# A change to a kernel

A Trainium2 kernel in raw Bass. Each change is traced through the code before it is run; then its result is given, and at the end why.

## The inputs

From the reference program:

~~~python
kernel_name = 'mk_adaln_d2_jaxref_r8_ca90e5'
~~~

The reference program's inputs, by name, type and shape:

~~~text
L0_attn_hidden_states: float32 [8, 256, 128]
L0_attn_Wq: float32 [128, 128]
L0_attn_bq: float32 [128]
L0_attn_Wv: float32 [128, 128]
L0_attn_bv: float32 [128]
L0_attn_anomaly_matrix: float32 [128, 128]
L0_ffn_router_w: float32 [128, 8]
L0_ffn_router_b: float32 [8]
L0_ffn_sw1: float32 [128, 256]
L0_ffn_sb1: float32 [256]
L0_ffn_sw2: float32 [256, 128]
L0_ffn_sb2: float32 [128]
L0_ffn_rw1: float32 [8, 128, 256]
L0_ffn_rb1: float32 [8, 256]
L0_ffn_rw2: float32 [8, 256, 128]
L0_ffn_rb2: float32 [8, 128]
L0_c: float32 [8, 128]
L0_wmod: float32 [128, 768]
L1_attn_Wq: float32 [128, 128]
L1_attn_bq: float32 [128]
L1_attn_Wk: float32 [128, 128]
L1_attn_bk: float32 [128]
L1_attn_Wv: float32 [128, 128]
L1_attn_bv: float32 [128]
L1_attn_temperature: float32 [16, 1, 1]
L1_ffn_gate_w: float32 [8, 128]
L1_ffn_w_gate: float32 [8, 128, 176]
L1_ffn_w_up: float32 [8, 128, 176]
L1_ffn_w_down: float32 [8, 176, 128]
L1_ffn_sw_gate: float32 [128, 176]
L1_ffn_sw_up: float32 [128, 176]
L1_ffn_sw_down: float32 [176, 128]
L1_ffn_shared_gate_w: float32 [1, 128]
L1_c: float32 [8, 128]
L1_wmod: float32 [128, 768]
~~~

## The kernel

This version passes the check below. Parts that the changes do not touch are left out, as marked.

~~~python
from contextlib import ExitStack
import concourse.bass as bass
from concourse import mybir
D = 128
B, S = 8, 256
TOK = B * S
NT = TOK // D
TPB = S // D
NP = B // 2
TPP = NT // NP
PT = TOK // NP
E = 8
H0 = 256
C0 = H0 // D
H1 = 176
F1 = (E + 1) * H1
C1 = -(-F1 // D)
FP = C1 * D
HEADS, DH = 16, 8
HPG = 4
NG = B * HEADS // HPG
GPB = HEADS // HPG
GPP = NG // NP
GT = HPG * DH * 2
KVR = 4
LAG = 4
GR = 4
STEPS0 = (E + 1) * C0
EPS = 1e-5
def two_block_adaln(nc, a, out, scratch):
    fp32, fp32r = mybir.dt.float32, mybir.dt.float32r
    bf16, u32 = mybir.dt.bfloat16, mybir.dt.uint32
    ACT, ALU, AX = mybir.ActivationFunctionType, mybir.AluOpType, mybir.AxisListType
    with ExitStack() as ctx:
        def sb(name, shape, dt=fp32):
            return ctx.enter_context(nc.sbuf_tensor(name, shape, dt))
        def sem(name):
            return ctx.enter_context(nc.semaphore(name))
        X = sb("X", [128, NT, D])
        SC = sb("SC", [128, NT, D])
        AO = SC
        XT = sb("XT", [128, TOK])
        XH = sb("XH", [128, 2, PT], fp32r)
        XL = sb("XL", [128, 2, PT], fp32r)
        qT = sb("qT", [128, TOK])
        with ExitStack() as early:
            def sb_early(name, shape, dt=fp32):
                return early.enter_context(nc.sbuf_tensor(name, shape, dt))
            PR = sb_early("PR", [128, NT, S])
            PRT = sb_early("PRT", [128, B, TPB, S])
            tqT = sb_early("tqT", [128, TOK])
            V = sb_early("V", [128, NT, D])
# ... lines 53 to 55 left out
        EX = sb("EX", [128, 3, HPG, 2 * S])
        VS = sb("VS", [128, 2, GPP, S], fp32r)
        KS = sb("KS", [128, 2, GPP, S], fp32r)
        HH = tqT
        ident = sb("ident", [128, 128])
        ones = sb("ones", [128, 128])
        iota = sb("iota", [128, E])
        yT = sb("yT", [128, 2, PT])
        tmp = sb("tmp", [128, 4, PT])
        hidf = tmp[:, 2:4, :]
        hidf0 = tmp
        with ExitStack() as first:
            stage0 = first.enter_context(nc.sbuf_tensor("stage0", [128, 2 * STEPS0 * D], fp32))
        with ExitStack() as between:
            EX3 = between.enter_context(nc.sbuf_tensor("EX3", [128, HPG, 2 * S], fp32))
        hidh = sb("hidh", [128, 3, PT], fp32r)
        hidl = sb("hidl", [128, 3, PT], fp32r)
        O = sb("O", [128, 2, GPB, S])
        def ex1(g, j):
            r = (g + 1) % 4
            return EX[:, r, j, :] if r < 3 else EX3[:, j, :]
        stage1 = tmp[:, :, :].rearrange("p r n -> p (r n)")[:, 0:FP]
        b0q = sb("b0q", [128, 1])
        rw0 = sb("rw0", [128, E]); rb0 = sb("rb0", [128, E])
        ub0 = sb("ub0", [128, E + 1, C0]); sb2 = sb("sb2", [128, 1])
        db0 = sb("db0", [128, D])
        w1q = sb("w1q", [128, D]); w1vk = sb("w1vk", [128, 2 * D]); b1q = sb("b1q", [128, 1])
        b1v = sb("b1v", [128, D]); b1kt = sb("b1kt", [128, 2, D])
        temp = sb("temp", [128, 2])
        rw1 = sb("rw1", [128, E + 1])
        WH = sb("WH", [128, 3 * FP], fp32r)
        WL = sb("WL", [128, 3 * FP], fp32r)
        wmod = sb("wmod", [128, 2, 6 * D])
        act_out = wmod[:, :, :].rearrange("p l n -> p (l n)").rearrange("p (r n) -> p r n", r=3)
        cT = sb("cT", [128, 2, B]); scT = sb("scT", [128, 2, B])
        G = sb("G", [128, GR, PT])
# ... lines 92 to 102 left out
        RP = 2 * TPP
# ... lines 104 to 107 left out
        W = sb("W", [128, RP, E + 1]); res = sb("res", [128, RP, E + 1])
        WT = sb("WT", [128, 2, PT])
        kvf = sb("kvf", [128, 2, 2, D])
        b1k = kvf[:, 0, 0, :]
        kvs = sb("kvs", [128, KVR, 4, D], fp32r)
        nm1 = sb("nm1", [128, 4, HPG, 2]); Z1 = sb("Z1", [128, 4, HPG, 2])
        rz1 = sb("rz1", [128, 4, HPG, 2])
        qs4 = sb("qs4", [128, 2, HPG, 2, HPG, DH])
        P = ctx.enter_context(nc.psum_tensor("P", [128, 8, PT], fp32))
        names = ["ld_c", "ld_i", "ld_mod0", "ld_mod1", "ld_b", "ld_w0", "ld_v0", "ld_up0", "ld_down0", "ld_w1", "ld_r1", "silu_done",
# ... lines 118 to 142 left out
        def per_partition(v, n):
            return v.rearrange("(p n) -> p n", n=n)
        def tiles(p):
            return range(TPP * p, TPP * p + TPP)
        def half(p):
            return slice(TPP * (p % 2), TPP * (p % 2) + TPP)
        def summed(n):
            return min(n, NP) * STEPS0 + max(n - NP, 0) * C1
        def cols(p):
            return slice(PT * p, PT * p + PT)
        def block0(i):
            return (i + E * C0) % STEPS0
        def experts_of(n):
            i = n % C1
            rows = range(i * D, i * D + D)
            return sorted({min(r // H1, E) for r in rows})
        def gate_loads(q):
            return 1 if q < NP * E else len(experts_of(q - NP * E))
        def gates_loaded(q):
            return 16 * sum(gate_loads(m) for m in range(q % GR, q + 1, GR))
        def gates_used(q):
            return C0 * (q + 1) if q < NP * E else NP * E * C0 + q - NP * E + 1
        N_LD = {"ld_c": 3, "ld_i": 1, "ld_mod0": 1, "ld_mod1": 1, "ld_b": 7, "ld_w0": 3, "ld_v0": 2, "ld_up0": 2, "ld_down0": 2, "ld_w1": 6, "ld_r1": 2}
        @block.sync
        def _(sp):
            def load(dst, src, name):
                sp.dma_start(dst, src).then_inc(s[name], 16)
            def load_x(p):
                sp.dma_start(X[:, TPP * p:TPP * p + TPP, :],
                             a["x"].rearrange("(t p) d -> p t d", p=128)[:, TPP * p:TPP * p + TPP, :]
                             ).then_inc(ld_x[p], 16)
# ... lines 174 to 217 left out
            def load_experts_1(w):
                sp.wait_ge(s["zeroed"], w + 1)
                if w < 2:
                    routed, shared = (("L1_ffn_w_gate", "L1_ffn_sw_gate"), ("L1_ffn_w_up", "L1_ffn_sw_up"))[w]
                    sp.dma_start(stage1[:, 0:E * H1].rearrange("p (e i) -> p e i", e=E),
                                 a[routed].rearrange("e d i -> d e i")).then_inc(s["stage_loaded"], 16)
                    sp.dma_start(stage1[:, E * H1:F1], a[shared]).then_inc(s["stage_loaded"], 16)
                else:
                    n = E * H1 // D
                    down = stage1.rearrange("p (c d) -> p c d", d=D)
                    sp.dma_start(down[:, 0:n, :],
                                 a["L1_ffn_w_down"].rearrange("e i d -> (e i) d").rearrange("(c p) d -> p c d", p=128)
                                 ).then_inc(s["stage_loaded"], 16)
                    sp.dma_start(down[:, n, :], a["L1_ffn_sw_down"][0:D, :]).then_inc(s["stage_loaded"], 16)
                    sp.dma_start(down[0:H1 - D, n + 1, :], a["L1_ffn_sw_down"][D:H1, :]
                                 ).then_inc(s["stage_loaded"], 16)
            def gates_store(n):
                sp.wait_ge(s["wt_sb"], n + 1)
                sp.dma_start(scratch["gw"][n, 0:E + n // NP, :], WT[0:E + n // NP, n % 2, :]).then_inc(gw_out, 16)
# ... lines 237 to 255 left out
            def kv_store(p, part=None):
                for t in tiles(p) if part is None else tiles(p)[2 * part:2 * part + 2]:
                    sp.wait_ge(s["kvs_ready"], t + 1)
                    sp.dma_start(scratch["kv"][:, t * D:(t + 1) * D, :].rearrange("o p c -> p o c"),
                                 kvs[:, t % KVR, :, :].bitcast(fp32)).then_inc(kv_out[t % KVR], 16)
            def kv_load(p, heads=range(HPG)):
                for r in range(KVR):
                    sp.wait_ge(kv_out[r], 16 * TPP * (p + 1) // KVR)
                if p >= 2:
                    sp.wait_ge(s["s1_ps"], HPG * GPP * (p - 1))
                for j in heads:
                    for dst, parts in ((VS, (0, 1, 0)), (KS, (2, 2, 3))):
                        for n, o in enumerate(parts):
                            src = scratch["kv"][o, cols(p), :].rearrange(
                                "(g j d h) c -> j d g (h c)", j=HPG, d=DH, h=2)[j]
                            sp.dma_start(dst[32 * j + DH * n:32 * j + DH * n + DH, p % 2, :, :].bitcast(fp32), src
                                         ).then_inc(kv_in[p], 16)
            def attention_out(b):
                sp.wait_ge(s["o1_ready"], GPB * (b + 1))
                for j in range(HPG):
                    dst = scratch["ao"][b * S:(b + 1) * S, :].rearrange(
                        "(g j d h) c -> j d g (h c)", j=HPG, d=DH, h=2)[j]
                    sp.dma_start(dst, O[32 * j:32 * j + DH, b % 2, :, :]).then_inc(ao_out[b], 16)
                sp.wait_ge(ao_out[b], 16 * HPG)
                sp.dma_start(AO[:, TPB * b:TPB * b + TPB, :],
                             scratch["ao"][b * S:(b + 1) * S, :].rearrange("(t p) c -> p t c", p=128)
                             ).then_inc(ao_in[b], 16)
            def store_rows(p):
                sp.wait_ge(s["z_read"], NP + p + 1)
                sp.dma_start(out.rearrange("(t p) d -> p t d", p=128)[:, TPP * p:TPP * p + TPP, :],
                             X[:, TPP * p:TPP * p + TPP, :]).then_inc(stored, 16)
# ... lines 287 to 291 left out
                    gate_load(p * E + e)
                    if p >= 2 and e == GR + 1:
                        kv_store(p - 2, 1)
                    if p >= 2 and e > GR + 1:
                        kv_load(p - 2, [2 * (e - GR - 2), 2 * (e - GR - 2) + 1])
                if p + 1 < NP:
                    gates_store(p + 1)
                    for e in range(GR):
                        gate_load((p + 1) * E + e)
                if p >= 1:
                    kv_store(p - 1, 0)
            kv_store(2, 1)
            load_experts_1(0)
            attention_out(0)
            kv_load(2)
            load_experts_1(1)
            attention_out(1)
            attention_out(2)
            kv_store(3)
            kv_load(3)
            attention_out(3)
            load_experts_1(2)
            attention_out(B - 4)
            attention_out(B - 3)
            gates_store(NP)
            for n in range(GR):
                gate_load(NP * E + n)
            attention_out(B - 2)
            attention_out(B - 1)
            for n in range(GR, NP * C1):
                p, i = divmod(n, C1)
                if p == 0 and i == 9:
# ... lines 324 to 332 left out
        def _(pool):
            nc.gpsimd.memset(ones[:, :], 1.0).then_inc(s["pool_const"], 1)
            nc.gpsimd.memset(mhalf[:, :], -0.5).then_inc(s["pool_const"], 1)
            nc.gpsimd.memset(phalf[:, :], 0.5).then_inc(s["pool_const"], 1)
# ... lines 337 to 339 left out
            def root(k, p):
                pool.wait_ge(s[f"ve_ready{k}"], p + 1)
                ts = slice(TPP * p, TPP * p + TPP)
                nc.gpsimd.tensor_tensor(rstd[:, k, ts], ve[:, k, ts], mhalf[:, 0:TPP], ALU.pow
                                        ).then_inc(s[f"rstd_ready{k}"], 1)
            def norm(p):
                pool.wait_ge(s["ss_ready"], p + 1)
                ts = slice(TPP * p, TPP * p + TPP)
                nc.gpsimd.tensor_tensor(nrm[:, ts], ss[:, ts], phalf[:, 0:TPP], ALU.pow
                                        ).then_inc(s["nrm_ready"], 1)
            def add_attention0(b):
                pool.wait_ge(s["c0_read"], b + 1)
                ts = slice(TPB * b, TPB * b + TPB)
                nc.gpsimd.tensor_tensor(X[:, ts, :], X[:, ts, :], ctmp[:, b % 2, :, :], ALU.add
                                        ).then_inc(s["x0_ready"], 1)
            def low_input(l, p):
                n = NP * l + p
                pool.wait_ge(s["xh_ready"], n + 1)
                nc.gpsimd.tensor_tensor(XL[:, p % 2, :], XT[:, cols(p)], XH[:, p % 2, :].bitcast(fp32), ALU.subtract
                                        ).then_inc(s["xl_ready"], 1)
# ... lines 360 to 376 left out
            def low_part(u, source):
                pool.wait_ge(s["high_ready"], u + 1)
                if u >= 3:
                    pool.wait_ge(s["down_done"], u - 2)
                nc.gpsimd.tensor_tensor(hidl[:, u % 3, :], source, hidh[:, u % 3, :].bitcast(fp32), ALU.subtract
                                        ).then_inc(s["low_ready"], 1)
# ... lines 383 to 391 left out
            def clear(w):
                if w == 0:
                    pool.wait_ge(s["down_done"], summed(NP))
                    pool.wait_ge(s["low_ready"], NP * STEPS0)
                else:
                    pool.wait_ge(s["w1_low"], 4 * w)
                if w < 2:
                    nc.gpsimd.memset(stage1[:, F1:FP], 0.0).then_inc(s["zeroed"], 1)
                else:
                    nc.gpsimd.memset(stage1[:, FP - D:FP], 0.0).then_inc(s["zeroed"], 1)
            def split(w, q):
                pool.wait_ge(s["stage_loaded"], 16 * (2, 4, 7)[w])
                c = slice(q * FP // 4, (q + 1) * FP // 4)
                d = slice(w * FP + q * FP // 4, w * FP + (q + 1) * FP // 4)
                nc.gpsimd.tensor_copy(WH[:, d], stage1[:, c]).then_inc(s["w1_high"], 1)
                pool.wait_ge(s["w1_high"], 4 * w + q + 1)
                nc.gpsimd.tensor_tensor(WL[:, d], stage1[:, c], WH[:, d].bitcast(fp32), ALU.subtract
                                        ).then_inc(s["w1_low"], 1)
            def queries(g):
                pool.wait_ge(s["rz_ready"], g + 1)
                pool.wait_ge(s["q1_sb"], g // GPP + 1)
                if g >= 2:
                    pool.wait_ge(s["c1_ps"], g - 1)
                q = qT[:, GT * g:GT * g + GT].rearrange("p (j d h) -> p j d h", j=HPG, d=DH)
                for h in range(2):
                    last = nc.gpsimd.tensor_tensor(
                        qs4[:, g % 2, :, h, :, :],
                        q[:, :, :, h].unsqueeze(2).broadcast_to([128, HPG, HPG, DH]),
                        rz1[:, g % 4, :, h].unsqueeze(2).unsqueeze(3).broadcast_to([128, HPG, HPG, DH]), ALU.mult)
                last.then_inc(s["qs_ready"], 1)
            def attention_residual(b):
                ts = slice(TPB * b, TPB * b + TPB)
                pool.wait_ge(ao_in[b], 16)
                nc.gpsimd.tensor_tensor(AO[:, ts, :], AO[:, ts, :],
                                        mrow1[:, b, :].unsqueeze(1).broadcast_to([128, TPB, D]), ALU.mult
                                        ).then_inc(s["gated"], 1)
                pool.wait_ge(s["gated"], b + 1)
                nc.gpsimd.tensor_tensor(X[:, ts, :], X[:, ts, :], AO[:, ts, :], ALU.add).then_inc(s["x1_ready"], 1)
            clear(0)
            for g in range(NG):
                if g == 4:
                    root(2, NP - 1)
                if g in (15, 22):
                    root(3, g // 22)
                queries(g)
                if g == 8:
                    clear(1)
                if g == 18:
                    clear(2)
                for w, quarters in enumerate(((4, 5, 6, 7), (11, 13, 15, 17), (23, 25, 26, 27))):
                    if g in quarters:
                        split(w, quarters.index(g))
                for p in range(2):
                    i = g - GPP * p
                    if i in (10, 12):
                        attention_residual(2 * p + i // 2 - 5)
                if g in (20, 26):
                    low_input(1, g // 26)
            for n in range(NP * C1):
                p, i = divmod(n, C1)
                low_part(NP * STEPS0 + n, hidf[:, n % 2, :])
                if p == 0 and i in (2, 4, 6, 8):
                    attention_residual(3 + i // 2)
                if p in (1, 2) and i == 3:
                    low_input(1, p + 1)
# ... lines 457 to 459 left out
        def _(dve):
            v = nc.vector
            step = [0]
            def link(ins):
                step[0] += 1
                ins.then_inc(s["v_step"], 1)
                dve.wait_ge(s["v_step"], step[0])
            def guard(dst, gate, tmp):
                v.tensor_scalar(tmp, gate, 0.0, 2.0, ALU.is_ge, ALU.mult)
                link(v.scalar_tensor_tensor(out=gate, in0=gate, scalar=-1.0, in1=gate, op0=ALU.mult, op1=ALU.max))
                link(v.tensor_scalar(gate, gate, 0.25, None, ALU.max))
                return v.scalar_tensor_tensor(out=dst, in0=tmp, scalar=-1.0, in1=gate,
                                              op0=ALU.add, op1=ALU.mult)
            def pair(p):
                return slice(TPP * p, TPP * p + TPP)
            def ln_stats(k, p, half=None):
                ts = {None: tiles(p), 0: tiles(p)[0:2], 1: tiles(p)[2:4]}[half]
                if k == 1:
                    dve.wait_ge(s["x0_ready"], 2 * p + (1 if half == 0 else 2))
                if k == 3:
                    dve.wait_ge(s["x1_ready"], 2 * p + (1 if half == 0 else 2))
                for t in ts:
                    last = v.bn_stats(st[:, t, :], X[:, t, :])
# ... lines 483 to 486 left out
                if half == 0:
                    return
                v.tensor_scalar(ve[:, k, pair(p)], mv[:, k, pair(p), 1], EPS, None, ALU.add
                                ).then_inc(s[f"ve_ready{k}"], 1)
            def ln_apply(k, p, half=None):
                dve.wait_ge(s[f"rstd_ready{k}"], p + 1)
                if k >= 1:
                    dve.wait_ge(s[f"xt_ps{k - 1}"], p + 1)
                for t in {None: tiles(p), 0: tiles(p)[0:2], 1: tiles(p)[2:4]}[half]:
                    last = v.tensor_scalar(SC[:, t, :], X[:, t, :], mv[:, k, t, 0:1],
                                           rstd[:, k, t:t + 1], ALU.subtract, ALU.mult)
                if half != 0:
                    last.then_inc(s[f"xn_ready{k}"], 1)
            def router_logits(l, p):
                n, n9, ts = NP * l + p, E + l, half(p)
                dve.wait_ge(s["r_ps"], n + 1)
                R = P[:, MISC, 0:TPP * n9].rearrange("p (t e) -> p t e", e=n9)
# ... lines 504 to 545 left out
            def gate_experts(l, p):
                n = NP * l + p
                dve.wait_ge(s["down_done"], summed(n + 1))
                if n >= 2:
                    dve.wait_ge(s["z_ps"], n - 1)
                bank = (bank_y0, bank_y1)[l][p]
                for h in range(2):
                    b = 2 * p + h
                    last = v.tensor_scalar(yT[:, n % 2, h * S:(h + 1) * S], P[:, bank, h * S:(h + 1) * S],
                                           sb2[:, :] if l == 0 else 0.0, mcol[:, l, 5, b:b + 1], ALU.add, ALU.mult)
                last.then_inc(s["y_sb"], 1)
            def add_experts(l, p):
                n = NP * l + p
                dve.wait_ge(s["z_ps"], n + 1)
                v.tensor_tensor(X[:, pair(p), :], X[:, pair(p), :],
                                P[:, MISC, :].rearrange("p (t d) -> p t d", d=D), ALU.add
                                ).then_inc(s["z_read"], 1)
                dve.wait_ge(s["z_read"], n + 1)
            def kv_values(t):
                n = t // 2
                dve.wait_ge(s["kv_ps"], n + 1)
                ps = P[:, bank_kv(n), (t % 2) * 2 * D:(t % 2) * 2 * D + 2 * D]
                v.tensor_tensor(kvf[:, t % 2, 0, :], ps[:, 0:D], b1v[:, :], ALU.add)
                link(v.scalar_tensor_tensor(out=kvf[:, t % 2, 1, :], in0=ps[:, D:2 * D],
                                            scalar=temp[:, t % 2:t % 2 + 1], in1=b1kt[:, t % 2, :],
                                            op0=ALU.mult, op1=ALU.add))
            def kv_parts(t):
                if t >= KVR:
                    dve.wait_ge(kv_out[t % KVR], 16 * (t // KVR))
                link(v.tensor_copy(kvs[:, t % KVR, 0:4:2, :], kvf[:, t % 2, :, :]))
                v.tensor_tensor(kvs[:, t % KVR, 1:4:2, :], kvf[:, t % 2, :, :],
                                kvs[:, t % KVR, 0:4:2, :].bitcast(fp32), ALU.subtract
                                ).then_inc(s["kvs_ready"], 1)
            def kv(*ts):
                for t in ts:
                    kv_values(t)
                    kv_parts(t)
# ... lines 583 to 595 left out
            def gate_rows():
                dve.wait_ge(s["gate_ps"], 1)
                v.tensor_copy(gr[:, :], P[0:B, bank_mod[1], ROWS_AT:ROWS_AT + 2 * D]).then_inc(s["gate_sb"], 1)
                dve.wait_ge(s["gate_sb"], 1)
                guard(gr[:, :], gr[:, :], grt[:, :]).then_inc(s["rows_ready"], 1)
            def squares_sum(p):
                dve.wait_ge(s["ss_ps"], p + 1)
                v.tensor_copy(ss[:, pair(p)], P[:, bank_ss[p], 0:TPP]).then_inc(s["ss_ready"], 1)
            def norms(p):
                dve.wait_ge(s["nrm_ready"], p + 1)
                link(v.tensor_scalar(rn[:, pair(p)], nrm[:, pair(p)], 1e-9, None, ALU.add))
                link(v.reciprocal(rn[:, pair(p)], rn[:, pair(p)]))
                if p >= 2:
                    dve.wait_ge(s["rn_ps"], p - 1)
                v.tensor_tensor(dg[:, p % 2, :, :], ident[:, :].unsqueeze(1).broadcast_to([128, TPP, D]),
                                rn[:, pair(p)].unsqueeze(2).broadcast_to([128, TPP, D]), ALU.mult
                                ).then_inc(s["dg_ready"], 1)
            def unit_input(p):
                dve.wait_ge(s["rn_ps"], p + 1)
                v.tensor_tensor(XT[:, cols(p)], XT[:, cols(p)], P[:, bank_rn[p], :], ALU.mult
                                ).then_inc(s["xt_sb0"], 1)
            def values(p):
                dve.wait_ge(s["v0_ps"], p + 1)
                v.tensor_tensor(V[:, pair(p), :],
                                P[:, bank_v0[p], :].rearrange("p (t d) -> p t d", d=D),
                                b0v[:, :].unsqueeze(1).broadcast_to([128, TPP, D]), ALU.add).then_inc(s["v0_sb"], 1)
            def maxima0(b):
                dve.wait_ge(s["s0_ps"], b + 1)
                ts = slice(TPB * b, TPB * b + TPB)
                v.tensor_reduce(nm0[:, ts], P[:, bank_s0(b), :].rearrange("p (i t) -> p i t", i=TPB),
                                AX.X, ALU.max, negate=True).then_inc(s["nm0_ready"], 1)
            def context0(b):
                dve.wait_ge(s["c0_ps"], b + 1)
# ... lines 629 to 640 left out
            def low_weights(n):
                dve.wait_ge(s["w0_high"], n + 1)
                c = slice(4 * D * n, 4 * D * n + 4 * D)
                v.tensor_tensor(WL[:, c], stage0[:, c], WH[:, c].bitcast(fp32), ALU.subtract
                                ).then_inc(s["w0_low"], 1)
            def statistics0(p):
                dve.wait_ge(ld_x[p], 16)
                ln_stats(0, p)
# ... lines 649 to 750 left out
            def maxima(g, h):
                bank = bank_s1(g, 2 * h)
                dve.wait_ge(s["s1_ps"], HPG * g + 2 * h + 2)
                v.tensor_reduce(nm1[:, g % 4, 2 * h:2 * h + 2, :],
                                P[:, bank:bank + 2, :].rearrange("p j (h s) -> p (j h) s", h=2),
                                AX.X, ALU.max, negate=True).then_inc(s["nm1_ready"], 1)
            def denominators(g):
                dve.wait_ge(s["e1_ready"], HPG * (g + 1))
                if g >= 4:
                    dve.wait_ge(s["qs_ready"], g - 3)
                v.reciprocal(rz1[:, g % 4, :, :], Z1[:, g % 4, :, :]).then_inc(s["rz_ready"], 1)
            def outputs(g):
                b = g // GPB
                dve.wait_ge(s["c1_ps"], g + 1)
                if b >= 2 and g % GPB == 0:
                    dve.wait_ge(ao_out[b - 2], 16 * HPG)
                v.tensor_copy(O[:, b % 2, g % GPB, :], P[:, BANK_C1, 0:S]).then_inc(s["o1_ready"], 1)
            maxima(0, 0)
            maxima(0, 1)
# ... lines 770 to 843 left out
        def _(act):
# ... lines 845 to 849 left out
            def modulate0(p):
                act.wait_ge(s["xt_ps0"], p + 1)
                act.wait_ge(s["mod_done"], 1)
                for h in range(2):
                    b = 2 * p + h
                    last = sc.activation(XT[:, b * S:(b + 1) * S], P[:, bank_xt0[p], h * S:(h + 1) * S],
                                         ACT.Identity, bias=mcol[:, 0, 0, b:b + 1], scale=mcol[:, 0, 1, b:b + 1])
                last.then_inc(s["hh_ready"], 1)
            def squares(p):
                act.wait_ge(s["hh_ready"], 2 * p + 1)
                sc.activation(HH[:, cols(p)], XT[:, cols(p)], ACT.Square).then_inc(s["hh_ready"], 1)
            def high_weights(n):
                c = slice(4 * D * n, 4 * D * n + 4 * D)
                sc.activation(WH[:, c], stage0[:, c], ACT.Copy).then_inc(s["w0_high"], 1)
            def queries0(p):
                act.wait_ge(s["q0_ps"], p + 1)
                sc.activation(qT[:, cols(p)], P[:, bank_q0[p], :], ACT.Identity, bias=b0q[:, :]).then_inc(s["q0_sb"], 1)
            def anomaly_queries(p):
                act.wait_ge(s["tq_ps"], p + 1)
                sc.activation(tqT[:, cols(p)], P[:, bank_tq[p], :], ACT.Copy, scale=D ** -0.5).then_inc(s["tq_sb"], 1)
            def modulate(k, p):
                l, m = ((0, 3), (1, 0), (1, 3))[k - 1]
                act.wait_ge(s[f"xt_ps{k}"], p + 1)
                for h in range(2):
                    b = 2 * p + h
                    last = sc.activation(XT[:, b * S:(b + 1) * S], P[:, MISC, h * S:(h + 1) * S], ACT.Identity,
                                         bias=mcol[:, l, m, b:b + 1], scale=mcol[:, l, m + 1, b:b + 1])
                last.then_inc(s[f"xt_sb{k}"], 1)
            def high_input(l, p):
                act.wait_ge(s[f"xt_sb{(1, 3)[l]}"], p + 1)
                if p >= 2:
                    act.wait_ge(s[("up_ps", "u_ps")[l]], (p - 1) * (STEPS0, C1)[l])
                sc.activation(XH[:, p % 2, :], XT[:, cols(p)], ACT.Copy).then_inc(s["xh_ready"], 1)
            def router_exp(l, p):
                act.wait_ge(s["rd_ready"], NP * l + p + 1)
                sc.activation(ex[:, half(p), 0:E + l], ld[:, half(p), 0:E + l], ACT.Exp).then_inc(s["rex_ready"], 1)
            def weights_out(l, p):
                n, n9 = NP * l + p, E + l
                act.wait_ge(s["wt_clear"], 1)
                act.wait_ge(s["wt_ps"], n + 1)
                sc.activation(WT[0:n9, p % 2, :], P[0:n9, MISC, :], ACT.Copy).then_inc(s["wt_sb"], 1)
            def numerators(b):
                act.wait_ge(s["nm0_ready"], b + 1)
                for i in range(TPB):
                    t = TPB * b + i
                    sc.activation(PR[:, t, :], P[:, bank_s0(b), i * S:(i + 1) * S], ACT.Exp,
                                  bias=nm0[:, t:t + 1], accum_out=Z0[:, t:t + 1]).then_inc(s["p0_ready"], 1)
            def numerators_back(b):
                act.wait_ge(s["pt_ps"], b + 1)
                sc.activation(PRT[:, b, :, :], P[:, bank_pt(b), :].rearrange("p (j q) -> p j q", j=TPB),
                              ACT.Copy).then_inc(s["pt_sb"], 1)
# ... lines 901 to 948 left out
            def queries_out(p):
                act.wait_ge(s["q1_ps"], p + 1)
                sc.activation(qT[:, cols(p)], P[:, MISC, :], ACT.Identity, bias=b1q[:, :]).then_inc(s["q1_sb"], 1)
            def high_part(u, source):
                if u >= 3:
                    act.wait_ge(s["down_done"], u - 2)
                sc.activation(hidh[:, u % 3, :], source, ACT.Copy).then_inc(s["high_ready"], 1)
            act.wait_ge(s["ld_b"], 16 * N_LD["ld_b"])
            act.wait_ge(s["ld_w1"], 16 * N_LD["ld_w1"])
            def high0(u):
                p, i = divmod(u, STEPS0)
                if i >= C0:
                    act.wait_ge(s["bc_read"], p * E * C0 + i - C0 + 1)
                    high_part(u, hidf0[:, u % 4, :])
                else:
                    act.wait_ge(s["act_ready"], u + 1)
                    high_part(u, act_out[:, u % 3, :])
            for u in range(NP * STEPS0):
# ... lines 967 to 969 left out
                if i < C0 and p >= 1:
                    act.wait_ge(s["low_ready"], (p - 1) * STEPS0 + C0)
                sc.activation(act_out[:, u % 3, :] if i < C0 else P[:, bank_up(u), :], P[:, bank_up(u), :], ACT.Gelu,
                              bias=ub0[:, e, c:c + 1]).then_inc(s["act_ready"], 1)
# ... lines 974 to 1013 left out
            def high1(n):
                act.wait_ge(s["bc_read"], NP * E * C0 + n + 1)
                high_part(base + n, hidf[:, n % 2, :])
            for n in range(NP * C1):
                p, i = divmod(n, C1)
                act.wait_ge(s["g_ps"], n + 1)
                if n >= 3:
                    act.wait_ge(s["u_read"], n - 2)
                else:
                    act.wait_ge(s["low_ready"], base)
                sc.activation(act_out[:, n % 3, :], P[:, bank_g(n), :], ACT.Silu).then_inc(s["gact_ready"], 1)
# ... lines 1025 to 1039 left out
        def _(pe):
            mm = nc.tensor.matmul
            reader = {}
            def claim(bank, who, value):
                if bank in reader:
                    pe.wait_ge(*reader[bank])
                reader[bank] = (s[who], value)
            def split_mm(bank, w, m, xh, xl, start, stop):
                mm(P[:, bank, :], WH[:, w:w + m], xh, start=start, stop=False)
                mm(P[:, bank, :], WL[:, w:w + m], xh, start=False, stop=False)
                return mm(P[:, bank, :], WH[:, w:w + m], xl, start=False, stop=stop)
            def modulation(k):
                l, m0, m1 = ((0, 0, 2), (0, 2, 6), (1, 0, 6))[k]
                for m in range(m0, m1):
                    at = mod_at[k] + (m - m0) * B
                    last = mm(P[:, bank_mod[k], at:at + B], wmod[:, l, m * D:(m + 1) * D],
                              scT[:, l, :], start=True, stop=True)
                last.then_inc(s["mod_ps"], 1)
                reader[bank_mod[k]] = (s["mod_sb"], min(2 * k, 2) + 1)
            def warm_up(n):
                for _ in range(n):
                    mm(P[:, BANK_WARM, 0:2 * D], ones[:, 0:D // 2].bitcast(bf16), ones[:, :].bitcast(bf16),
                       start=True, stop=True)
            def transpose_tokens(k, p, bank):
                pe.wait_ge(s[f"xn_ready{k}"], p + 1)
                claim(bank, f"xt_sb{k}", p + 1)
                for i, t in enumerate(tiles(p)):
                    last = nc.tensor.transpose(P[:, bank, i * D:(i + 1) * D], SC[:, t, :], ident[:, :])
                last.then_inc(s[f"xt_ps{k}"], 1)
            def transpose0(p):
                transpose_tokens(0, p, bank_xt0[p])
                reader[bank_xt0[p]] = (s["hh_ready"], 2 * p + 1)
            def gate_rows():
                for l in range(2):
                    at = ROWS_AT + l * D
                    last = mm(P[0:B, bank_mod[1], at:at + D], scT[:, l, :], wmod[:, l, 2 * D:3 * D],
                              start=True, stop=True)
                last.then_inc(s["gate_ps"], 1)
            def squares_sum(p):
                pe.wait_ge(s["pool_const"], 3)
                pe.wait_ge(s["hh_ready"], 2 * p + 2)
                claim(bank_ss[p], "ss_ready", p + 1)
                for i, t in enumerate(tiles(p)):
                    last = mm(P[:, bank_ss[p], i:i + 1], HH[:, t * D:(t + 1) * D], ones[:, 0:1], start=True, stop=True)
                last.then_inc(s["ss_ps"], 1)
            def norms(p):
                pe.wait_ge(s["dg_ready"], p + 1)
                claim(bank_rn[p], "xt_sb0", p + 1)
                mm(P[:, bank_rn[p], :], ones[:, :], dg[:, p % 2, :, :].rearrange("p t d -> p (t d)"),
                   start=True, stop=True).then_inc(s["rn_ps"], 1)
            def project_q0(p):
                pe.wait_ge(s["xt_sb0"], p + 1)
                claim(bank_q0[p], "q0_sb", p + 1)
                mm(P[:, bank_q0[p], :], w0q[:, :], XT[:, cols(p)], start=True, stop=True).then_inc(s["q0_ps"], 1)
            def project_v0(p):
                claim(bank_v0[p], "v0_sb", p + 1)
                for i, t in enumerate(tiles(p)):
                    last = mm(P[:, bank_v0[p], i * D:(i + 1) * D], XT[:, t * D:(t + 1) * D], w0v[:, :],
                              start=True, stop=True)
                last.then_inc(s["v0_ps"], 1)
            def anomaly_queries(p):
                pe.wait_ge(s["q0_sb"], p + 1)
                claim(bank_tq[p], "tq_sb", p + 1)
                mm(P[:, bank_tq[p], :], w0a[:, :], qT[:, cols(p)], start=True, stop=True).then_inc(s["tq_ps"], 1)
            def scores0(b):
                pe.wait_ge(s["tq_sb"], b // 2 + 1)
                claim(bank_s0(b), "p0_ready", TPB * (b + 1))
                for i in range(TPB):
                    t = TPB * b + i
                    last = mm(P[:, bank_s0(b), i * S:(i + 1) * S], qT[:, t * D:(t + 1) * D],
                              tqT[:, b * S:(b + 1) * S], start=True, stop=True)
                last.then_inc(s["s0_ps"], 1)
            def transpose_numerators(b):
                pe.wait_ge(s["p0_ready"], TPB * (b + 1))
                claim(bank_pt(b), "pt_sb", b + 1)
                for j in range(TPB):
                    for i in range(TPB):
                        last = nc.tensor.transpose(P[:, bank_pt(b), j * S + i * D:j * S + (i + 1) * D],
                                                   PR[:, TPB * b + i, j * D:(j + 1) * D], ident[:, :])
                last.then_inc(s["pt_ps"], 1)
            def context0(b):
                pe.wait_ge(s["pt_sb"], b + 1)
                pe.wait_ge(s["v0_sb"], b // 2 + 1)
                claim(bank_c0(b), "c0_read", b + 1)
                for i in range(TPB):
                    for j in range(TPB):
                        last = mm(P[:, bank_c0(b), i * D:(i + 1) * D], PRT[:, b, j, i * D:(i + 1) * D],
                                  V[:, TPB * b + j, :], start=(j == 0), stop=(j == TPB - 1))
                last.then_inc(s["c0_ps"], 1)
            def route(l, p):
                n, n9, k = NP * l + p, E + l, (1, 3)[l]
                pe.wait_ge(s[f"xt_sb{k}"], p + 1)
                claim(MISC, "rd_ready", n + 1)
                for i, t in enumerate(tiles(p)):
                    last = mm(P[:, MISC, i * n9:(i + 1) * n9], XT[:, t * D:(t + 1) * D],
                              (rw0, rw1)[l][:, :], start=True, stop=True)
                last.then_inc(s["r_ps"], 1)
            def weights_back(l, p):
                n, n9 = NP * l + p, E + l
                pe.wait_ge(s["w_ready"], n + 1)
                claim(MISC, "wt_sb", n + 1)
                for i, t in enumerate(tiles(p)):
                    last = nc.tensor.transpose(P[0:n9, MISC, i * D:(i + 1) * D],
                                               W[:, TPP * (p % 2) + i, 0:n9], ident[:, :])
                last.then_inc(s["wt_ps"], 1)
            def tokens_back(l, p):
                n = NP * l + p
                pe.wait_ge(s["y_sb"], n + 1)
                claim(MISC, "z_read", n + 1)
                for i in range(TPP):
                    last = nc.tensor.transpose(P[:, MISC, i * D:(i + 1) * D], yT[:, n % 2, i * D:(i + 1) * D],
                                               ident[:, :])
                last.then_inc(s["z_ps"], 1)
            def project_q(p):
                pe.wait_ge(s["xt_sb2"], p + 1)
                claim(MISC, "q1_sb", p + 1)
                mm(P[:, MISC, :], w1q[:, :], XT[:, cols(p)], start=True, stop=True).then_inc(s["q1_ps"], 1)
            def project_kv(n):
                claim(bank_kv(n), "kvs_ready", 2 * n + 2)
                for i in range(2):
                    t = 2 * n + i
                    last = mm(P[:, bank_kv(n), i * 2 * D:(i + 1) * 2 * D], XT[:, t * D:(t + 1) * D],
                              w1vk[:, :], start=True, stop=True)
                last.then_inc(s["kv_ps"], 1)
# ... lines 1164 to 1230 left out
            context0(7)
            pe.wait_ge(s["w0_low"], -(-STEPS0 // 4))
            pe.wait_ge(s["ld_b"], 16 * N_LD["ld_b"])
            pe.wait_ge(s["ld_w1"], 16 * N_LD["ld_w1"])
            def down0(u):
                p, i = divmod(u, STEPS0)
                if u == 0:
                    pe.wait_ge(s["w0_low"], 2 * STEPS0 // 4)
                if i == 0:
                    claim(bank_y0[p], "y_sb", p + 1)
                pe.wait_ge(s["high_ready"], u + 1)
                pe.wait_ge(s["low_ready"], u + 1)
                last = split_mm(bank_y0[p], (STEPS0 + block0(i)) * D, D, hidh[:, u % 3, :], hidl[:, u % 3, :],
                                i == 0, i == STEPS0 - 1)
                last.then_inc(s["down_done"], 1)
                if i == C0:
                    pe.wait_ge(s["wt_sb"], p + 1)
                    mm(P[:, bank_y0[p], :], db0[:, :], WT[:, p % 2, :], start=False, stop=False)
            for u in range(NP * STEPS0):
                p, i = divmod(u, STEPS0)
                if i == 0:
                    pe.wait_ge(s["xl_ready"], p + 1)
                if i < C0:
                    claim(bank_up(u), "act_ready", u + 1)
                else:
                    claim(bank_up(u), "bc_read", p * E * C0 + i - C0 + 1)
                split_mm(bank_up(u), block0(i) * D, D, XH[:, p % 2, :], XL[:, p % 2, :], True, True
                         ).then_inc(s["up_ps"], 1)
                if u >= LAG:
                    down0(u - LAG)
                if p + 1 < NP:
                    if i == 2:
# ... lines 1263 to 1267 left out
                if p >= 1:
# ... lines 1269 to 1274 left out
                    if i == 17:
                        project_kv(2 * p - 2)
                if p >= 2 and i == 3:
                    project_kv(2 * p - 3)
            def scores(g, half):
                p = g // GPP
                if g % GPP == 0:
                    pe.wait_ge(kv_in[p], 16 * 6 * HPG)
                for j in (2 * half, 2 * half + 1):
                    claim(bank_s1(g, j), "e1_ready", HPG * g + j + 1)
                    for h in range(2):
                        last = mm(P[:, bank_s1(g, j), h * S:(h + 1) * S],
                                  KS[32 * j:32 * j + 3 * DH, p % 2, g % GPP, h * D:(h + 1) * D],
                                  VS[32 * j:32 * j + 3 * DH, p % 2, g % GPP, :], start=True, stop=True)
                    last.then_inc(s["s1_ps"], 1)
            def context(g, h):
                if h == 0:
                    claim(BANK_C1, "o1_ready", g + 1)
                    pe.wait_ge(s["qs_ready"], g + 1)
                for j in range(HPG):
                    last = mm(P[32 * j:32 * j + 32, BANK_C1, 0:S],
                              qs4[:, g % 2, j, h, :, :].rearrange("p r d -> p (r d)"),
                              ex1(g, j)[:, h * S:(h + 1) * S], start=(h == 0), stop=(h == 1))
                if h == 1:
                    last.then_inc(s["c1_ps"], 1)
            scores(0, 0)
            down0(NP * STEPS0 - 4)
            scores(0, 1)
            for u in range(NP * STEPS0 - 3, NP * STEPS0):
                down0(u)
            scores(1, 0)
            project_kv(2 * NP - 3)
            def gate_up(n):
                p, i = divmod(n, C1)
                if i == 0:
                    pe.wait_ge(s["xl_ready"], NP + p + 1)
                claim(bank_u(n), "bc_read", NP * E * C0 + n + 1)
                split_mm(bank_u(n), FP + i * D, D, XH[:, p % 2, :], XL[:, p % 2, :], True, True).then_inc(s["u_ps"], 1)
                claim(bank_g(n), "gact_ready", n + 1)
                split_mm(bank_g(n), i * D, D, XH[:, p % 2, :], XL[:, p % 2, :], True, True).then_inc(s["g_ps"], 1)
            for g in range(NG):
                if g == NG - 1:
                    pe.wait_ge(s["w1_low"], 12)
                    gate_up(0)
                for half in range(2):
                    if g + 1 < NG and (g, half) != (0, 0):
                        scores(g + 1, half)
                    if g >= 2:
                        context(g - 2, half)
                if g == 2:
                    tokens_back(0, NP - 1)
                if g == 6:
                    transpose_tokens(2, NP - 1, MISC)
                if g in (7, 11):
                    project_kv(2 * NP - 2 + g // 11)
                if g == 18:
                    pe.wait_ge(s["ld_r1"], 16 * N_LD["ld_r1"])
                if g in (18, 24):
                    transpose_tokens(3, g // 24, MISC)
                if g in (20, 26):
                    route(1, g // 26)
                if g == 21:
                    project_q(NP - 1)
                if g == 27:
                    weights_back(1, 0)
            for half in range(2):
                context(NG - 2, half)
            gate_up(1)
            for half in range(2):
                context(NG - 1, half)
            base = NP * STEPS0
            def down1(n):
                p, i = divmod(n, C1)
                u = base + n
                if i == 0:
                    claim(bank_y1[p], "y_sb", NP + p + 1)
                pe.wait_ge(s["high_ready"], u + 1)
                pe.wait_ge(s["low_ready"], u + 1)
                last = split_mm(bank_y1[p], 2 * FP + i * D, D, hidh[:, u % 3, :], hidl[:, u % 3, :],
                                i == 0, i == C1 - 1)
                last.then_inc(s["down_done"], 1)
            for n in range(NP * C1):
                p, i = divmod(n, C1)
                if n >= 2:
                    gate_up(n)
                if n >= LAG:
                    down1(n - LAG)
                if n == 2:
                    weights_back(1, 1)
                if p in (1, 2):
                    if i == 2:
                        transpose_tokens(3, p + 1, MISC)
                    if i == 4:
                        route(1, p + 1)
                    if i == 11:
                        weights_back(1, p + 1)
                if p >= 1 and i == 7:
                    tokens_back(1, p - 1)
            for n in range(NP * C1 - LAG, NP * C1):
                down1(n)
            tokens_back(1, NP - 1)
bank_xt0 = [4, 5, 5, 5]
bank_ss = [2, 1, 2, 6]
bank_rn = [7, 2, 7, 6]
bank_q0 = [4, 4, 6, 7]
bank_v0 = [7, 7, 7, 6]
bank_tq = [6, 6, 7, 6]
bank_mod = [0, 3, 3]
mod_at = [0, 0, 4 * B]
ROWS_AT = 2 * D
BANK_WARM = 7
MISC = 7
BANK_C1 = 6
bank_y0 = [5, 6, 5, 6]
bank_y1 = [5, 4, 5, 4]
def bank_up(u):
    return u % 4
def bank_kv(n):
    return 4 if n < 2 * NP - 3 else MISC
def bank_s0(b):
    return b % 2
def bank_pt(b):
    return 2 + b % 2
def bank_c0(b):
    return 4 + b % 2
def bank_s1(g, j):
    return 2 * ((2 * g + j // 2) % 3) + j % 2
def bank_g(n):
    return (3, 1)[n % 2]
def bank_u(n):
    return (2, 0, 6)[n % 3]
_NAMED = ["L0_wmod", "L1_wmod", "L0_attn_anomaly_matrix", "L0_attn_bq", "L0_attn_bv",
          "L0_ffn_router_w", "L0_ffn_router_b", "L0_ffn_sw1", "L0_ffn_sw2", "L0_ffn_sb2",
          "L0_ffn_rw1", "L0_ffn_rw2", "L0_ffn_rb2", "L1_attn_Wq", "L1_attn_Wk", "L1_attn_Wv",
          "L1_attn_bq", "L1_attn_bk", "L1_attn_bv", "L1_ffn_w_gate", "L1_ffn_w_up",
          "L1_ffn_w_down", "L1_ffn_sw_gate", "L1_ffn_sw_up", "L1_ffn_sw_down"]
def kernel(**inputs):
    import numpy as np
    import concourse.bacc as bacc
    from concourse.bass_utils import run_bass_kernel_spmd as run
    arrays = {n: np.ascontiguousarray(inputs[n]) for n in _NAMED}
    def put(name, array):
        arrays[name] = np.ascontiguousarray(array)
    put("x", np.asarray(inputs["L0_attn_hidden_states"]).reshape(TOK, D))
    put("c0T", np.asarray(inputs["L0_c"]).T)
    put("c1T", np.asarray(inputs["L1_c"]).T)
# ... lines 1421 to 1430 left out
    aps = {n: nc.dram_tensor(f"in_{n}", v.shape, mybir.dt.float32, kind="ExternalInput").ap()
           for n, v in arrays.items()}
    out = nc.dram_tensor("out", (TOK, D), mybir.dt.float32, kind="ExternalOutput").ap()
    scratch = {"kv": nc.dram_tensor("kv_parts", (4, TOK, D), mybir.dt.float32, kind="Internal").ap(),
               "gr": nc.dram_tensor("gate_cols", (2, B, D), mybir.dt.float32, kind="Internal").ap(),
               "gw": nc.dram_tensor("gate_rows", (2 * NP, E + 1, PT), mybir.dt.float32, kind="Internal").ap(),
               "ao": nc.dram_tensor("attention_rows", (TOK, D), mybir.dt.float32, kind="Internal").ap()}
    two_block_adaln(nc, aps, out, scratch)
    r = run(nc, [{f"in_{n}": v for n, v in arrays.items()}], core_ids=[0])
    return r.results[0]["out"].reshape(B, S, D)
~~~

## The check

Each version is built for the chip and then run in the instruction-level simulator with its race detector on. The run must end, and the outputs must be finite and agree with the reference within bounds. A version can fail by a data race, a semaphore race, a deadlock, NaN or inf, wrong values, a read of memory that it has not written, or a refusal by the build. The simulator fills memory that was never written with NaN and refuses most reads of bytes that still belong to an earlier tile. The race detector takes semaphore waits and drains, with what follows from them, as order. Queue order serves between TensorE's matmuls and transposes, except in the row-tile case below; on another engine it does not order a compute instruction's write after an earlier compute instruction's read, whatever the distance. It also counts as data races, when nothing orders them, two engines on one PSUM bank and 32-partition quadrant, reads included; two matmuls from different row tiles of one tiling mode into one bank and quadrant; and two Pool instructions in which different Q7 cores both read or both write the same 16 partitions, the cores being counted from each operand's start partition. A wait on an engine's compute instruction covers its earlier compute instructions. Most reads of SBUF or PSUM bytes last written under another tensor's name are refused, padding included.

## Change 1, to the kernel above

~~~diff
--- before.py
+++ after.py
@@ -304,8 +304,8 @@
             load_experts_1(0)
             attention_out(0)
             kv_load(2)
+            attention_out(1)
             load_experts_1(1)
-            attention_out(1)
             attention_out(2)
             kv_store(3)
             kv_load(3)
@@ -438,7 +438,7 @@
                     clear(1)
                 if g == 18:
                     clear(2)
-                for w, quarters in enumerate(((4, 5, 6, 7), (11, 13, 15, 17), (23, 25, 26, 27))):
+                for w, quarters in enumerate(((4, 5, 6, 7), (14, 15, 16, 17), (23, 25, 26, 27))):
                     if g in quarters:
                         split(w, quarters.index(g))
                 for p in range(2):
@@ -1060,6 +1060,9 @@
                 for _ in range(n):
                     mm(P[:, BANK_WARM, 0:2 * D], ones[:, 0:D // 2].bitcast(bf16), ones[:, :].bitcast(bf16),
                        start=True, stop=True)
+            def dense(bank):
+                mm(P[:, bank, :], ones[:, 0:D // 2].bitcast(bf16),
+                   ones[:, :].bitcast(bf16).unsqueeze(1).broadcast_to([128, 2, 2 * D]), start=True, stop=True)
             def transpose_tokens(k, p, bank):
                 pe.wait_ge(s[f"xn_ready{k}"], p + 1)
                 claim(bank, f"xt_sb{k}", p + 1)
@@ -1290,6 +1293,8 @@
             def context(g, h):
                 if h == 0:
                     claim(BANK_C1, "o1_ready", g + 1)
+                    for _ in range(HPG if g < NG - 2 else 0):
+                        dense(BANK_C1)
                     pe.wait_ge(s["qs_ready"], g + 1)
                 for j in range(HPG):
                     last = mm(P[32 * j:32 * j + 32, BANK_C1, 0:S],
@@ -1297,13 +1302,6 @@
                               ex1(g, j)[:, h * S:(h + 1) * S], start=(h == 0), stop=(h == 1))
                 if h == 1:
                     last.then_inc(s["c1_ps"], 1)
-            scores(0, 0)
-            down0(NP * STEPS0 - 4)
-            scores(0, 1)
-            for u in range(NP * STEPS0 - 3, NP * STEPS0):
-                down0(u)
-            scores(1, 0)
-            project_kv(2 * NP - 3)
             def gate_up(n):
                 p, i = divmod(n, C1)
                 if i == 0:
@@ -1312,6 +1310,13 @@
                 split_mm(bank_u(n), FP + i * D, D, XH[:, p % 2, :], XL[:, p % 2, :], True, True).then_inc(s["u_ps"], 1)
                 claim(bank_g(n), "gact_ready", n + 1)
                 split_mm(bank_g(n), i * D, D, XH[:, p % 2, :], XL[:, p % 2, :], True, True).then_inc(s["g_ps"], 1)
+            scores(0, 0)
+            down0(NP * STEPS0 - 4)
+            scores(0, 1)
+            for u in range(NP * STEPS0 - 3, NP * STEPS0):
+                down0(u)
+            scores(1, 0)
+            project_kv(2 * NP - 3)
             for g in range(NG):
                 if g == NG - 1:
                     pe.wait_ge(s["w1_low"], 12)
@@ -1321,6 +1326,10 @@
                         scores(g + 1, half)
                     if g >= 2:
                         context(g - 2, half)
+                if g < 2:
+                    pe.wait_ge(s["y_sb"], NP)
+                    for _ in range(HPG):
+                        dense(BANK_C1)
                 if g == 2:
                     tokens_back(0, NP - 1)
                 if g == 6:
@@ -1337,9 +1346,10 @@
                     project_q(NP - 1)
                 if g == 27:
                     weights_back(1, 0)
+            gate_up(1)
             for half in range(2):
                 context(NG - 2, half)
-            gate_up(1)
+            gate_up(2)
             for half in range(2):
                 context(NG - 1, half)
             base = NP * STEPS0
@@ -1355,7 +1365,7 @@
                 last.then_inc(s["down_done"], 1)
             for n in range(NP * C1):
                 p, i = divmod(n, C1)
-                if n >= 2:
+                if n >= 3:
                     gate_up(n)
                 if n >= LAG:
                     down1(n - LAG)
@@ -1386,7 +1396,7 @@
 MISC = 7
 BANK_C1 = 6
 bank_y0 = [5, 6, 5, 6]
-bank_y1 = [5, 4, 5, 4]
+bank_y1 = [5, 6, 5, 6]
 def bank_up(u):
     return u % 4
 def bank_kv(n):
@@ -1402,7 +1412,7 @@
 def bank_g(n):
     return (3, 1)[n % 2]
 def bank_u(n):
-    return (2, 0, 6)[n % 3]
+    return (2, 0, 4)[n % 3]
 _NAMED = ["L0_wmod", "L1_wmod", "L0_attn_anomaly_matrix", "L0_attn_bq", "L0_attn_bv",
           "L0_ffn_router_w", "L0_ffn_router_b", "L0_ffn_sw1", "L0_ffn_sw2", "L0_ffn_sb2",
           "L0_ffn_rw1", "L0_ffn_rw2", "L0_ffn_rb2", "L1_attn_Wq", "L1_attn_Wk", "L1_attn_Wv",
~~~

### Trace

1. The diff, in its order.
 - SP: `attention_out(1)` goes ahead of `load_experts_1(1)`; touches `ao_out[1]`, `ao_in[1]`, `stage_loaded`, `zeroed`.
 - Pool: the quarters of `split(1, .)` become groups 14 to 17 instead of 11, 13, 15, 17; touches `stage1`, `WH`, `WL`, `w1_high`, `w1_low`.
 - PE: new `dense(bank)`, reading `ones` as bf16 and writing all of one bank.
 - PE: `context(g, 0)` issues four `dense(BANK_C1)` for g below 30, in bank 6.
 - PE: the scores/down0 prologue is placed after the definition of `gate_up`.
 - PE: at g = 0 and 1, a wait `y_sb >= 4` and four `dense(BANK_C1)`.
 - PE: `gate_up(1)` goes ahead of `context(30)`, `gate_up(2)` ahead of `context(31)`; the tail loop begins `gate_up` at 3.
 - Banks: `bank_y1` [5,4,5,4] becomes [5,6,5,6]; `bank_u` (2,0,6) becomes (2,0,4).

2. Constants: NT = 16, NP = 4, NG = 32, GPB = 4, GPP = 8, STEPS0 = 18, C1 = ceil(1584/128) = 13, so the tail has 52 steps.

3. SP and Pool together: can the new order form a cycle? SP does `attention_out(0)`, `kv_load(2)`, `attention_out(1)`, `load_experts_1(1)`. `attention_out(1)` waits `o1_ready >= 8`, thus `outputs(7)`, thus `context(7)`, issued on PE at g = 9 behind `qs_ready >= 8`. Pool gives that in `queries(7)`. Pool first needs the second load at g = 14, in `pool.wait_ge(s["stage_loaded"], 16 * (2, 4, 7)[w])`, that is 64. Between, `attention_residual(0)` at g = 10 and `attention_residual(1)` at g = 12 wait for `ao_in[0]` and `ao_in[1]`, both now issued by SP before the load. `load_experts_1(1)` waits `zeroed >= 2`, which Pool gives at g = 8. No arrow goes from SP's step to a later Pool step.

4. The later Pool trips: `split(1, 3)` is at g = 17; `clear(2)` at g = 18 waits `w1_low >= 8`, which the four splits reach. SP's third load waits `zeroed >= 3`, so `stage1` is not overwritten while still being read. `attention_out(2)` needs `o1_ready` 12 and comes after the load, and Pool wants it at g = 18. PE's `w1_low >= 12` comes only at g = 31. The order of the semaphore counts is unchanged.

5. Operands of `dense`. `ones[:, 0:64]` as bf16 is 128 columns, so M = 128. The moving operand is [128, 2, 256] with a step of 0, N = 512, and the output is 512 fp32, one bank: within the limit of one bank per matmul in the Trainium skill's "PSUM — Partial Sum Buffer". The bits of 1.0 read as bf16 are 1.0 and 0, so finite. `warm_up` already reads these two views at 256 columns. Whether the builder wants the ranks of output and moving operand to agree is not shown; the element counts agree, and the access pattern is expressible as steps and counts. `ones` is set by Pool and waited for through `pool_const` in `squares_sum`.

6. Does `dense` in `context` spoil the result or meet a reader? The line `claim(BANK_C1, "o1_ready", g + 1)` stands before it and waits for the previous reader: for g = 0, (`y_sb`, 4); for g = 5, (`o1_ready`, 5); so DVE has copied the bank out. The real matmuls then run with `start=(h == 0)`, which clears and overwrites each 32-partition quadrant; only columns 0 to 255 are read. The claim holds until h = 1 ends, and h = 1 issues no dense. All these matmuls have 128 rows, so no two row tiles are involved, and queue order serves for PE writes.

7. The `dense` at g < 2 has no claim. Bank 6 held `bank_y0[3]`; its reader is `gate_experts(0, 3)`, whose last instruction raises `y_sb` to 4. `pe.wait_ge(s["y_sb"], NP)` is exactly that. The reader entry remains (`y_sb`, 4), right for `context(0, 0)`. Scores use banks 0 to 5 and never 6.

8. Can that wait hang? At g = 0, PE has issued every `down0`, `scores(0)`, `scores(1, 0)`, `project_kv(5)` and `scores(1, 1)`. `gate_experts(0, 3)` itself needs `down_done >= 72` and `z_ps >= 2`, both behind PE. It would hang only if DVE ran `maxima(2, .)` or something from `context(0)` before it. DVE's order there is left out. The old code required `y_sb` 4 at g = 2 in `tokens_back(0, 3)`, which permits `maxima(2, .)` ahead, so the printed lines do not fully close this. They give no evidence of such a placement either.

9. `gate_up(0)` at g = 31: banks 2 and 3, last used by `scores(30, 1)`. `gate_up(1)`: banks 0 and 1, last used by `scores(31, 1)` (63 % 3 = 0), so waits `e1_ready` 127 and 128. Those exponentials need `s1_ps`, `nm1_ready`, and their ring slot; slot (31 + 1) % 4 = 0 was read by `context(27)`, already issued. `context(30)` is not needed.

10. `gate_up(2)`: bank 4, last used by `scores(31, 0)` with j = 0, `e1_ready` 125; bank 3 waits `gact_ready >= 1`, the Silu of step 0. That Silu needs `g_ps >= 1` and `low_ready >= 72`, both available. Whether ACT puts anything dependent on `context(31)` ahead is left out, but `modulate(3, 2)` needs a transpose issued at n = 15, and `weights_out(1, 1)` a transpose at n = 2 after `gate_up(2)`, so neither precedes. Bank 6, the old choice, would have needed `context(31)`; the new bank 4 avoids that.

11. The tail: u banks cycle 2, 0, 4, g banks 3, 1, y banks 5, 6; MISC is 7. All are disjoint. `down1(0)` claims bank 5 after `e1_ready` 126; `down1(13)` claims bank 6 after `o1_ready` 32; p = 2 and 3 wait `y_sb` 5 and 6. `gate_experts` reads `(bank_y0, bank_y1)[l][p]`, so its reads follow. The maps swap 4 and 6 consistently. A first trip past the move, `gate_up(3)`, claims bank 2 with `bc_read` 65 and bank 1 with `gact_ready` 2.

12. Aliasing: `EX3` is allocated and released, then `hidh` and `hidl` follow. `EX3` is 8 KiB per partition and `hidh` 6 KiB, so they overlap. `context(30)` reads `EX3`, because (30 + 1) % 4 = 3. Can `high1(0)` write `hidh` slot 0 first? It waits `bc_read >= 65`, after `gate_up(0)`'s results, and `down_done`. If ACT's place for it follows Silu(1) only, the old order `context(30)` before `gate_up(1)` was the cover, and the move removes that one.

13. Another cover exists if DVE runs `outputs(30)`, which waits `c1_ps >= 31`, before the first expert multiply. Likewise if `high1(0)` follows Silu(2): `gate_up(2)` still lies after `context(30)` on PE. `gate_up(0)` was already ahead of `context(30)` in the passing code, so a `high1` directly behind Silu(0) had to rely on DVE or an explicit wait. The DVE and ACT lines that decide are left out.

14. The added trips leave `reader` consistent, since `dense` changes no entry, and each removed `gate_up` call has a moved twin: n = 0, 1, 2 ahead of the loop, 3 to 51 inside, each once, so `u_ps` and `g_ps` counts stay in order.

15. Weighing: no certain fault. The riskiest access is the `hidh` write over `EX3` before `context(30)` has read it, a possible race; the likely closing line is the DVE wait `dve.wait_ge(s["c1_ps"], g + 1)` in `outputs` ahead of the expert work. Next is a hang at `y_sb >= 4`. For the `dense` writes in `context`, `claim(BANK_C1, "o1_ready", g + 1)` closes. The forecast is a pass.

Verdict before the run: it passes the check (chance of passing: 70 in 100).

### Result

The version failed with a data race.

~~~text
RaceCondition: Single-core race (core 0)
WRITE(hidh) without proper synchronization with prior op READ(EX3) which is PE instruction #1407, but this WRITE is only synchronized with PE instructions through #1406.
Prior Instruction I-6390 :  PE Matmult wait:S[qs_ready]>=31 out=[dt.float32@P_set+3072:[[4096, 32], [1, 256]]] in=[dt.float32@EX3_set:[[2048, 128], [1, 256]], dt.float32@qs4_set:[[512, 128], [1, 32]]] start_tensor_calc=True stop_tensor_calc=False tile_size=(128, 32) tile_position=(0, 0) 
Current Instruction I-4042 : ACT Activation wait:S[down_done]>=70 out=[dt.float32r@hidh_set:[[1536, 128], [1, 512]]] in=[dt.float32@tmp_set+1024:[[2048, 128], [1, 512]], 0, 1, 0] func=ActivationFunctionType.Copy  update:S[high_ready]++1
~~~

## Trying a fix

Steps 12 and 13 found this fault: the `hidh` write waiting `down_done>=70` is `high1(0)`, and PE #1407 is the first `EX3` read of `context(30)`, now behind `gate_up(1)`. A repair can order `high1(0)` after `c1_ps >= 31`; an ACT wait keeps the moved `gate_up` calls.

~~~diff
--- before.py
+++ after.py
@@ -1013,4 +1013,6 @@
             base = NP * STEPS0
             def high1(n):
+                if n == 0:
+                    act.wait_ge(s["c1_ps"], NG - 1)
                 act.wait_ge(s["bc_read"], NP * E * C0 + n + 1)
                 high_part(base + n, hidf[:, n % 2, :])
~~~

`c1_ps` reaches 31 on the last matmul of `context(30)`, after both `EX3` halves are read. Later `hidh` writes follow on ACT, and Pool's `hidl` writes follow through `high_ready`. The new risk is a cycle: `context(30)` needs `o1_ready` 30 and `qs_ready` 31, and neither appears to need `high1(0)`, though DVE's tail order is left out. A second hidden race around the moved `gate_up(2)` weighs little. A pass is expected. Chance of passing: 87 in 100.

The patched version passed the check.

The run confirms that the wait cures the race and that no hang follows in the simulator; the patched version was not run on a chip. The moved `gate_up` calls and the `dense` matmuls stay. Given up is `high1(0)` starting before all heads of `context(30)` end. Issuing `context(NG - 2, half)` before `gate_up(1)` again would also serve, but undoes a moved line. That DVE's order leaves no cycle was a guess at left-out lines.

## Why change 1 failed

The deciding rule, stated in the check, is that a wait on an engine's compute instruction covers its earlier compute instructions, not later ones. The message ends the write's cover at #1406, just before the first matmul of `context(30)`, so the write was behind `g_ps` 2, which the last matmul of `gate_up(1)` raises. Before the change the two `context(NG - 2, half)` calls preceded `gate_up(1)`, so the same wait covered them.

A chip would be exposed too (not run): the Trainium skill's "Trainium Architecture — The Big Picture" says engines run independently and unsynchronised access to one memory is a real hazard.

The trace in hindsight. Step 12 found the exact pair and said that the move removes the old cover if `high1(0)` follows Silu(1) only. Step 13 then offered "Another cover exists if DVE runs `outputs(30)`", and step 15 called that "the likely closing line" without deriving it. The message shows that nothing ordered the pair.

The printed waits could have been followed. `down_done` at 70 belongs to block 0. `bc_read >= 65` likely needs the gate row, and SP loads that after `attention_out(B - 3)`, whose wait, `o1_ready` 24, reaches `context(23)`, and after `gates_store(NP)`, whose wait, `wt_sb` 5, reaches `weights_back(1, 0)` at g = 27, behind `context(25)`. `g_ps` 2 stops at `gate_up(1)`, now ahead of `context(30)`. None of these waits reaches `context(30)`, no printed line puts `outputs(30)` ahead of the first expert multiply, and the finding should have stood as the forecast.

Step 13's alternative, that `high1(0)` follows Silu(2), does not fit either: a wait for `gate_up(2)` would cover `context(30)`, contrary to the message.

Step 10's remark that bank 6 would have needed `context(31)` holds only for the old place of `gate_up(2)`. At the new place the claim on bank 6 would have waited for `o1_ready` 31, hence for `context(30)`.

The wait at which step 8 left a hang open, `pe.wait_ge(s["y_sb"], NP)`, is also in the patched version, and no hang occurs in its simulator run.

To carry over. When an instruction whose semaphore another engine waits on is moved ahead of other reads or writes on its own engine, list the bytes those touch. Then require an order, by waits or drains and what follows from them, before each later conflicting access of the same bytes by another engine, under the same name or another.
